# A change to a kernel

A Trainium2 kernel in raw Bass. Each change is traced through the code before it is run; then its result is given, and at the end why.

## The inputs

From the reference program:

~~~python
kernel_name = 'mk_adaln_ffn_d4_seqx_r8_fb1cd3'
~~~

The reference program's inputs, by name, type and shape:

~~~text
x: float32 [4, 256, 256]
fside_BxSxS_0: float32 [4, 256, 256]
cond_512: float32 [4, 64]
L0_cond_w: float32 [256]
L0_cond_u: float32 [256]
L0_ffn_w_gate: float32 [1024, 256]
L0_ffn_w_up: float32 [1024, 256]
L0_ffn_w_down: float32 [256, 1024]
L1_cond_w: float32 [256]
L1_cond_u: float32 [256]
L1_ffn_rw1: float32 [256, 128]
L1_ffn_rw2: float32 [128, 8]
L1_ffn_w1: float32 [8, 256, 1024]
L1_ffn_b1: float32 [8, 1024]
L1_ffn_w2: float32 [8, 1024, 256]
L1_ffn_b2: float32 [8, 256]
L2_cond_w: float32 [256]
L2_cond_u: float32 [256]
L2_ffn_wq_gate: int32 [704, 256]
L2_ffn_s_gate: float32 [704]
L2_ffn_wq_up: int32 [704, 256]
L2_ffn_s_up: float32 [704]
L2_ffn_wq_down: int32 [256, 704]
L2_ffn_s_down: float32 [256]
L3_cond_w: float32 [256]
L3_cond_u: float32 [256]
L3_ffn_ln_w: float32 [256]
L3_ffn_ln_b: float32 [256]
L3_ffn_W1: float32 [1024, 256]
L3_ffn_b1: float32 [1024]
L3_ffn_W2: float32 [256, 1024]
L3_ffn_b2: float32 [256]
~~~

## The kernel

This version passes the check below. Parts that the changes do not touch are left out, as marked.

~~~python
from contextlib import ExitStack
import concourse.bass as bass
from concourse import mybir
P = 128
ALU = mybir.AluOpType
ACT = mybir.ActivationFunctionType
F32 = mybir.dt.float32
F32R = mybir.dt.float32r
BF16 = mybir.dt.bfloat16
I32 = mybir.dt.int32
I16 = mybir.dt.int16
U32 = mybir.dt.uint32
AX = mybir.AxisListType
MAGIC = 1.5 * 2.0 ** 23
def bass_adaln_ffn_stack(nc: bass.Bass, A, out: bass.AP):
    B, S, C = A["x_bsc"].shape[0], 256, 256
    NT = B * S
    T = NT // P
    KC = C // P
# ... lines 20 to 22 left out
    E = A["moe_w1"].shape[0]
# ... lines 24 to 27 left out
    H3 = 1024
    HC3 = H3 // P
    NB = C // 32
    RING = 3
    TILES = (2 * NT + E) // P + E
    with ExitStack() as ctx:
# ... lines 34 to 53 left out
        big = sb("big", [P, 16384])
# ... lines 55 to 60 left out
        identb = sb("identb", [P, P], BF16)
        pick = sb("pick", [P, P], BF16)
        onesf = sb("onesf", [P, P])
        magic = sb("magic", [P, 2])
        w3T = sb("w3T", [P, 2, KC * H3], BF16)
        ps = [ctx.enter_context(nc.psum_tensor(f"bank{i}", [P, 512], F32)) for i in range(8)]
        wgu = big[:, 0:4096].rearrange("p (m k h) -> p m k h", m=2, k=KC)
        wd = big[:, 4096:6144].rearrange("p (c n) -> p c n", c=HC0)
        wgu_t = big[:, 6144:8192].bitcast(BF16).rearrange("p (m k h) -> p m k h", m=2, k=KC)
        wd_t = big[:, 8192:9216].bitcast(BF16).rearrange("p (c n) -> p c n", c=HC0)
        z = big[:, 9216:13312].rearrange("p (t h) -> p t h", t=4)
        q0T = big[:, 13312:14336].bitcast(BF16).rearrange("p (k t) -> p k t", k=KC)
        q2T = [big[:, w:w + 512].bitcast(BF16).rearrange("p (c t) -> p c t", c=HC0) for w in (14336, 14848)]
# ... lines 74 to 76 left out
        dc = [w3T[:, k].bitcast(F32) for k in range(2)]
        r0 = [big[:, 13312:14336], big[:, 14336:15360], yT[:, 0], yT[:, 0]]
        swept = [(df, db, nf, nb), (yT[:, 0], yT[:, 1], big[:, 11264:12288], big[:, 12288:13312])]
        swept += [swept[0], swept[0]]
        gv0 = [gv, big[:, 15360:16384], gv, gv]
        decay0 = [decay, big[:, 9216:9216 + NT + 1], decay, decay]
        silu0 = big[:, 15360:16384].rearrange("p (b n) -> p b n", b=2)
        W2_AT = KC * HI
        EW = W2_AT + IC * C
        hT = [yT[:, k].rearrange("p (c t) -> p c t", c=IC) for k in range(2)]
        W1_AT = RING * EW + NT
        b1r = big[0:E, W1_AT:W1_AT + HI]
        b1s = big[:, W1_AT + W2_AT:W1_AT + W2_AT + IC * TILES].rearrange("p (c j) -> p c j", c=IC)
        w1c = [w3T[:].rearrange("p m n -> p (m n)").bitcast(F32), big[:, W1_AT:W1_AT + W2_AT], y1[:].rearrange("p t c -> p (t c)")]
        gcT = big[0:2 * E, RING * EW:RING * EW + NT]
        yr = [y1[:], g[:, 0].rearrange("p k (a c) -> p (k a) c", c=C)]
# ... lines 93 to 98 left out
        br = scr[:, 6656:7296].bitcast(BF16)
        G = T // 2
        h2T = [big[:, 1536 * j:1536 * (j + 1)].rearrange("p (c t) -> p c t", c=HC2) for j in range(2)]
        silu2 = [big[:, 13824 + 512 * j:14336 + 512 * j] for j in range(3)]
        y3 = [big[:, 3840 + 512 * j:4352 + 512 * j] for j in range(2)]
        res = big[:, 4864:5888].bitcast(BF16).rearrange("p (t c) -> p t c", t=T)
        xh = big[:, 5888:6400].rearrange("p (t c) -> p t c", t=2)
        hb = big[:, 6400:6656].bitcast(BF16).rearrange("p (t c) -> p t c", t=2)
        hq = [big[:, 6656 + 256 * j:6912 + 256 * j].bitcast(BF16).rearrange("p (t c) -> p t c", t=2) for j in range(2)]
        hqT = [big[:, 7168 + 256 * j:7424 + 256 * j].bitcast(BF16).rearrange("p (k t) -> p k t", k=KC) for j in range(2)]
        a3 = [big[:, 7680 + 512 * j:8192 + 512 * j].bitcast(BF16) for j in range(2)]
        gl3 = [big[:, 8704 + 512 * j:9216 + 512 * j].bitcast(BF16) for j in range(2)]
        m3 = big[:, 9728:10752]
# ... lines 112 to 117 stand in the diff
        w3q = v[:].rearrange("p k t -> p (k t)").bitcast(BF16).rearrange("p (m n) -> p m n", m=2)
        r3t = g[:, 1].rearrange("p k t -> p (k t)").rearrange("p (t c) -> p t c", t=T)
        ss = small[:, 0:8]
        amax = small[:, 8:16]
        r_ = small[:, 16:24]
# ... lines 123 to 130 left out
        cb = sb("cb", [2 * E, C])
        xg = sb("xg", [P, 3, C])
        ygT = sb("ygT", [P, 2, KC, P])
        nident = ygT[:, 0, 0]
        yo = sb("yo", [P, 2, C])
        squares0 = [xg[:, j // 2].bitcast(BF16)[:, (j % 2) * C:(j % 2 + 1) * C] for j in range(6)] + \
                   [yo[:, 0].bitcast(BF16)[:, j * C:(j + 1) * C] for j in range(2)]
        zeros = sb("zeros", [P, C])
        tri = sb("tri", [P, P])
        Y1 = nc.dram_tensor("token_rows", (1 + NT, C), F32, kind="Internal").ap()
        YT = nc.dram_tensor("choice_rows", (1 + 2 * NT + E, C), F32, kind="Internal").ap()
# ... lines 142 to 185 left out
        NAMES = """zeroed ld_sgu ld_v ld_small ld_w ld_w3 ld_cb y1_ready y1_tr cum_ready
# ... lines 187 to 192 left out
            down_ready x_l0 sig1 yT_ready rh_ready rh_gelu logits lg_shift lg_exp masks_ready             gate_ready gcT_tr gcT_ready ps1_ready ps2_ready bias_ready l1_done             w3q w3t w3_copy l2_int xt2_tr sig2 y2_ready y2h_ready y2T_ready gu2_ready silu2_ready h2_ready down2 x_l2             r3_tr r3_copy sig3 y3_ready var3 pow3 hq3 hq3_tr hq3T u3_ready a3_ready g3_ready q3_ready
            q3_tr q3T_ready d3_ready ob_ready x_done stored w3_copy2 r3_copy2 bias_added br_ready b1_ready ld_b1 b1_turned b1s_ready w1_ready y1_stored a_ready b_ready rows_ps rows_ready ek_free zero_row""".split()
# ... lines 195 to 197 left out
        ld_yr = [sem(f"ld_yr_{p}") for p in range(G)]
        block = ctx.enter_context(nc.Block())
        HP2 = HC2 // 2
        turns = ["x0"]
        for p in range(G):
            turns += [(p, c, m) for c in range(HP2) for m in range(2)]
            if p == 0:
                turns += ["x1", "x2"]
# ... lines 206 to 211 stand in the diff
            n = turns.index(turn) - 3
            if n < 0:
                return None
            last = turns[n]
            if isinstance(last, str):
                return "sig2", int(last[1]) + 1
            return ("h2_ready" if last[2] else "silu2_ready"), HP2 * last[0] + last[1] + 1
        def tile_cols(i):
            return slice(i * P, (i + 1) * P)
        def down_bank(i):
            return ps[4][:, 0:C] if i == T - 1 else ps[2][:, (i % 2) * C:(i % 2 + 1) * C]
# ... lines 223 to 226 left out
        def transpose_w3(pe, te):
            pe.wait_ge(s["w3q"], 2)
            for b in range(4):
                bank = ps[b][:].bitcast(BF16)
                for j in range(8):
                    if b < 2:
                        src = w3q[:, 0, j * C + b * P:j * C + (b + 1) * P]
                    else:
                        c, k = 4 * (b - 2) + j // 2, j % 2
                        src = w3q[:, 1, k * H3:(k + 1) * H3].rearrange("p (i r) -> p r i", r=HC3)[:, c]
                    ins = te.transpose(bank[:, j * P:(j + 1) * P], src, identb[:])
                ins.then_inc(s["w3t"], 1)
        @block.sync
        def _(sp):
            sp.dma_start(cond[:], A["cond"].unsqueeze(0).to_broadcast([P, B, A["cond"].shape[1]])).then_inc(s["ld_small"], 16)
# ... lines 242 to 251 left out
            sp.dma_start(cb[E:2 * E, :], A["moe_b2"]).then_inc(s["ld_b2"], 16)
            sp.dma_start(sgu, A["s_gu"]).then_inc(s["ld_sgu"], 16)
            sp.wait_ge(s["zeroed"], 1)
            sp.dma_start(Y1[0:1, :], zeros[0:1, :]).then_inc(s["zero_row"], 16)
            sp.wait_ge(s["x_l0"], T)
            sp.dma_start(b1r, A["moe_b1"]).then_inc(s["ld_b1"], 16)
            for e in range(E):
# ... lines 259 to 263 left out
                at = (e % RING) * EW
# ... lines 265 to 271 left out
            sp.dma_start(cb[0:E, :], YT[1 + 2 * NT:1 + 2 * NT + E, :]).then_inc(s["ld_cb"], 16)
            sp.wait_ge(s["ratio_ready"], 4)
            sp.wait_ge(s["ps1_ready"], 2 * TILES)
            for p in range(G):
                for k in range(2):
                    at = 1 + k * NT + 2 * p * P
                    sp.dma_start(yr[k][:, 2 * p:2 * p + 2], YT[at:at + 2 * P, :].rearrange("(t p) c -> p t c", p=P)).then_inc(ld_yr[p], 16)
            out_v = out.rearrange("b (s p) c -> p (b s) c", p=P)
            for i in range(T):
                sp.wait_ge(s["x_done"], i + 1)
# ... lines 282 to 284 left out
        def _(pool):
            gp = nc.gpsimd
            steps = [0]
            def link(ins):
                steps[0] += 1
                ins.then_inc(s["pool_step"], 1)
                pool.wait_ge(s["pool_step"], steps[0])
            gp.memset(zeros[:], 0.0).then_inc(s["zeroed"], 1)
# ... lines 293 to 321 left out
            gp.tensor_copy(identb[:], identf[:]).then_inc(s["consts"], 1)
# ... lines 323 to 335 left out
            def bias_term(n):
                if n == 0:
                    link(gp.memset(pick[:], 0.0))
                    for row in (0, 64, 96):
                        link(gp.memset(pick[row:row + 1, :], 1.0))
                    pool.wait_ge(s["ld_l3rows"], 16 * 5)
                    link(gp.tensor_copy(br, brf))
                elif n == 4:
                    gp.tensor_copy(br[96:P], brf[96:P]).then_inc(s["br_ready"], 1)
                    pool.wait_ge(s["br_ready"], 1)
                elif n == 2:
                    link(gp.tensor_copy(br[64:P], brf[64:P]))
                else:
                    part = slice(64, P) if n == 1 else slice(96, P)
                    link(gp.tensor_tensor(brf[part], brf[part], br[part], ALU.subtract))
            for j in range(TILES + 5):
# ... lines 352 to 356 left out
                if j == 5:
                    pool.wait_ge(s["rowo_ready"], 1)
                if j >= 6:
                    pool.wait_ge(yg_stored[(j - 6) % 2], 16 * ((j - 6) // 2 + 1))
                if j >= TILES:
# ... lines 362 to 368 stand in the diff
                                          in_=yo[:, (j - 5) % 2], in_offset=None).then_inc(yg_stored[(j - 5) % 2], 16)
            for p in range(G):
                power(p, s["var3"], p + 1, r_[:, 2 * p:2 * p + 2], ss[:, 2 * p:2 * p + 2], s["pow3"])
        @block.scalar
        def _(act):
            sc = nc.scalar
            steps = [0]
            def link(ins):
                steps[0] += 1
                ins.then_inc(s["act_step"], 1)
                act.wait_ge(s["act_step"], steps[0])
# ... lines 380 to 390 left out
            def decay_of(n):
                if n >= 2:
                    act.wait_ge(s["swept"], 4 if n == 2 else 12)
                sc.activation(decay0[n], template, ACT.Copy, scale=ew[:, n // KC, n % KC:n % KC + 1]).then_inc(s["decay_ready"], 1)
# ... lines 395 to 401 left out
            def ternary(m):
                src = wgu[:, m] if m < 2 else wd
                dst = wgu_t[:, m] if m < 2 else wd_t
                link(sc.activation(src, src, ACT.Identity, bias=magic[:, 0:1], scale=wscale[:, m:m + 1]))
                sc.activation(dst, src, ACT.Sign, bias=magic[:, 1:2]).then_inc(s["w_ternary"], 1)
# ... lines 407 to 409 left out
            for b in range(B):
                ins = sc.activation(decay[:, b * S + 1:(b + 1) * S], tf[:, 2, b:b + 1].to_broadcast([P, S - 1]), ACT.Copy,
# ... lines 412 to 430 left out
            for b in range(B):
                yb = y0t[:, 2 * b:2 * b + 2]
                sc.activation(yb, yb, ACT.Copy, scale=tf[:, 0, b:b + 1]).then_inc(s["sx_ready"], 1)
# ... lines 434 to 470 left out
            def evict(i):
                for h in range(2):
# ... lines 473 to 475 left out
                    sc.activation(q2T[i % 2][:, 4 * h:4 * h + 4], ps[h][:].rearrange("p (c t) -> p c t", c=4),
                                  ACT.Identity, bias=magic[:, 1:2]).then_inc(s["q2T_ready"], 1)
# ... lines 478 to 499 left out
            for i in range(T):
                act.wait_ge(s["x_l0"], i + 1)
                sc.activation(y1[:, i], x[:, i], ACT.Sigmoid).then_inc(s["sig1"], 1)
            for h in range(2):
                for k in range(KC):
                    act.wait_ge(s["y1_tr"], 2 * h + k + 1)
                    sc.activation(yT[:, k, h * 512:(h + 1) * 512], ps[4 + 2 * h + k][:], ACT.Copy).then_inc(s["yT_ready"], 1)
# ... lines 507 to 513 left out
            def copy_gcT(h):
                act.wait_ge(s["gcT_tr"], h + 1)
                sc.activation(gcT[:, h * 512:(h + 1) * 512], ps[6][0:2 * E, :], ACT.Copy).then_inc(s["gcT_ready"], 1)
            def copy_w1(j):
                at = act.value_load(table[0:1, j:j + 1], min_val=0, max_val=(RING - 1) * EW)
# ... lines 519 to 524 left out
                sc.activation(w1c[j % 3], big[:, bass.ds(at, W2_AT)], ACT.Copy).then_inc(s["w1_ready"], 1)
# ... lines 526 to 528 left out
            sc.activation(b1s, ps[5][:, 0:IC * TILES].rearrange("p (c j) -> p c j", c=IC), ACT.Copy).then_inc(s["b1s_ready"], 1)
            def copy_xT(j):
# ... lines 531 to 533 left out
                sc.activation(ygT[:, j % 2].rearrange("p k t -> p (k t)"), ps[0][:, 0:C], ACT.Copy).then_inc(s["xt_copy"], 1)
            def gelu_tile(j):
                if j >= 2:
                    act.wait_ge(s["ps2_ready"], j - 1)
                for c in range(IC):
                    if c % 4 == 0:
                        act.wait_ge(s["ps1_ready"], 2 * j + c // 4 + 1)
                    ins = sc.activation(hT[j % 2][:, c], ps[1 + 2 * (j % 2) + c // 4][:, (c % 4) * P:(c % 4 + 1) * P], ACT.Gelu,
                                        bias=b1s[:, c, j:j + 1])
                    if c % 4 == 3:
                        ins.then_inc(s["h1_ready"], 1)
            def store_yo(j):
# ... lines 546 to 548 left out
                sc.activation(yo[:, j % 2], ps[5 + 2 * (j % 2)][:, 0:C], ACT.Copy).then_inc(s["yo_ready"], 1)
# ... lines 550 to 553 left out
            def load_w3():
                act.wait_ge(s["ek_free"], 1)
                act.dma_start(w3nat[0].rearrange("p (c k) -> p c k", c=HC3),
                              A["w3a"].rearrange("(p c) k -> p c k", c=HC3)).then_inc(s["ld_w3"], 16)
# ... lines 558 to 563 left out
            def load_rows():
                act.wait_ge(s["ratio_ready"], 4)
                for dst, n in ((sdrow, "s_down"), (lnw, "ln_w"), (lnb, "ln_b"), (brf[:, 0:H3], "b3a"), (brf[:, H3:H3 + C], "b3b")):
                    act.dma_start(dst, A[n].unsqueeze(0).to_broadcast([P, A[n].shape[0]])).then_inc(s["ld_l3rows"], 16)
            for j in range(TILES):
                if j == 15:
                    load_w3()
                elif j == 17:
                    load_rows()
                elif j == 18:
                    load_l2()
                gelu_tile(j)
                if j == TILES - 1:
                    sc.preload_act_table(ACT.Sigmoid)
# ... lines 578 to 586 left out
            for b in range(2, 4):
                act.wait_ge(s["w3t"], b + 1)
                sc.activation(w3T[:, 1, (b - 2) * 1024:(b - 1) * 1024], ps[b][:].bitcast(BF16), ACT.Copy).then_inc(s["w3_copy2"], 1)
            for b in range(2, 4):
                act.wait_ge(s["r3_tr"], b + 1)
                sc.activation(r3t[:, 2 * b:2 * b + 2].rearrange("p t c -> p (t c)"), ps[4 + b][:], ACT.Copy).then_inc(s["r3_copy2"], 1)
            def sigmoid_l2(p):
                act.wait_ge(s["xt2_tr"], p + 1)
                sc.activation(yT[:, :, 256 * p:256 * (p + 1)], bank_of(f"x{p}")[:].rearrange("p (k t) -> p k t", k=KC),
                              ACT.Sigmoid).then_inc(s["sig2"], 1)
            def head_y2(p):
# ... lines 598 to 600 left out
                sc.activation(y2r[:, p % 2, 0], yT[:, :, 256 * p:256 * (p + 1)], ACT.Copy).then_inc(s["y2h_ready"], 1)
            def sigmoid_l3(p):
                act.wait_ge(s["x_l2"], p + 1)
                if p >= 2:
                    act.wait_ge(s["y3_ready"], p - 1)
                sc.activation(y3[p % 2], x[:, 2 * p:2 * p + 2].rearrange("p t c -> p (t c)"), ACT.Sigmoid).then_inc(s["sig3"], 1)
            def silu_l2(p, c):
# ... lines 608 to 611 left out
                for j in range(2):
                    ins = sc.activation(silu2[n % 3][:, 256 * j:256 * j + 256], bank_of((p, c, 0))[:, 256 * j:256 * j + 256], ACT.Silu,
                                        scale=sgu[:, 0, 2 * c + j:2 * c + j + 1])
                ins.then_inc(s["silu2_ready"], 1)
            def copy_hqT(p):
# ... lines 617 to 628 stand in the diff
                sc.activation(gl3[i % 2], a3[i % 2], ACT.Gelu_apprx_tanh).then_inc(s["g3_ready"], 1)
            def copy_q3T(i):
                act.wait_ge(s["q3_tr"], i + 1)
                if i >= 2:
# ... lines 633 to 643 stand in the diff
            sc.preload_act_table(ACT.Silu)
            for p in range(G + 2):
                if 1 <= p <= G:
# ... lines 647 to 652 stand in the diff
                    silu_l2(p, 0)
                if p >= 2:
                    copy_q3T(2 * p - 4)
                if p < G:
                    silu_l2(p, 1)
                if p >= 2:
                    copy_ob(2 * p - 4)
                if p >= 1 and p + 1 < G:
                    head_y2(p + 1)
                if p < G:
                    silu_l2(p, 2)
                if p == 0:
# ... lines 665 to 676 stand in the diff
        def _(dve):
            ve = nc.vector
            steps = [0]
            def link(ins):
                steps[0] += 1
                ins.then_inc(s["dve_step"], 1)
                dve.wait_ge(s["dve_step"], steps[0])
# ... lines 684 to 806 left out
            ve.tensor_scalar(ss, ss, 1.0 / C, 1e-6, ALU.mult, ALU.add).then_inc(s["stat_tok"], 1)
# ... lines 808 to 909 left out
            ve.tensor_tensor(lg, l_ps, rmax.unsqueeze(2).to_broadcast([P, T, E]), ALU.subtract).then_inc(s["lg_shift"], 1)
# ... lines 911 to 948 left out
            for k in range(2):
                c = slice(k * T, (k + 1) * T)
                ve.tensor_tensor(in_slot[:, c], iota_r[:].unsqueeze(1).to_broadcast([P, T, P]),
                                 slot_of[:, 1, c].unsqueeze(2).to_broadcast([P, T, P]), ALU.is_equal).then_inc(s["a_ready"], 1)
# ... lines 953 to 993 left out
            for m in range(2):
                w3v = w3nat[m].rearrange("p (n j) -> p n j", j=32)
                half = ex_w[m][:, 1].unsqueeze(2).to_broadcast([P, 64, 32])
# ... lines 997 to 1000 left out
                ve.tensor_tensor(w3q[:, m].rearrange("p (n j) -> p n j", j=32), w3v, half, ALU.subtract).then_inc(s["w3q"], 1)
# ... lines 1002 to 1009 left out
            ve.tensor_tensor(qd, qd, sdrow.unsqueeze(1).to_broadcast([P, HC2, C]), ALU.mult).then_inc(s["l2_int"], 1)
            for b in range(2):
                dve.wait_ge(s["w3t"], b + 1)
                ve.tensor_copy(w3T[:, 0, b * 1024:(b + 1) * 1024], ps[b][:].bitcast(BF16)).then_inc(s["w3_copy"], 1)
# ... lines 1014 to 1017 left out
            ve.tensor_copy(b1t.rearrange("p (r i) -> p r i", r=HC3),
                           br[:, 0:H3].rearrange("p (i r) -> p r i", r=HC3)).then_inc(s["b1_ready"], 1)
            def pair(w, p):
                return w[:, 2 * p:2 * p + 2].rearrange("p t c -> p (t c)")
            def combine(p):
                dve.wait_ge(s["bias_ready"], p + 1)
                ve.tensor_tensor(pair(x, p), pair(x, p), ps[bias_banks[p]][:], ALU.add).then_inc(s["bias_added"], 1)
                for i in (2 * p, 2 * p + 1):
                    dve.wait_ge(ld_yr[p], 32)
                    dve.wait_ge(s["bias_added"], p + 1)
                    link(ve.scalar_tensor_tensor(x[:, i], yr[0][:, i], top[:, 0, i:i + 1], x[:, i], ALU.mult, ALU.add))
                    ve.scalar_tensor_tensor(x[:, i], yr[1][:, i], top[:, 1, i:i + 1], x[:, i], ALU.mult, ALU.add).then_inc(s["l1_done"], 1)
# ... lines 1030 to 1047 left out
            def add_l2(p):
                dve.wait_ge(s["down2"], p + 1)
                dve.wait_ge(s["l1_done"], 2 * p + 2)
                ve.tensor_tensor(pair(x, p), pair(x, p), ps[3][:], ALU.add).then_inc(s["x_l2"], 1)
            def norm_stats(p):
# ... lines 1053 to 1055 left out
                ve.tensor_tensor(pair(res, p), y3[p % 2], pair(r3t, p), ALU.mult).then_inc(s["y3_ready"], 1)
# ... lines 1057 to 1064 left out
            def norm_apply(p):
                for t in range(2):
                    ins = ve.scalar_tensor_tensor(xh[:, t], res[:, 2 * p + t], mv3[:, 2 * p + t, 0:1], lnw, ALU.subtract, ALU.mult)
# ... lines 1068 to 1074 left out
            def norm_scales(p):
# ... lines 1076 to 1081 left out
                ve.tensor_scalar(hinverse.bitcast(I16), bits, -1.0 / 65536, 260.0 * 128, ALU.mult, ALU.add)
                link(ve.tensor_scalar(hunit.bitcast(I16), bits, 1.0 / 65536, -6.0 * 128, ALU.mult, ALU.add))
            def norm_quant(p):
                hb3 = hb.rearrange("p t (n j) -> p (t n) j", j=32)
                link(ve.tensor_tensor(hb3, hb3, hinverse.unsqueeze(2).to_broadcast([P, 16, 32]), ALU.mult))
                link(ve.tensor_scalar(hb.bitcast(I16), hb, 127.0, None, ALU.min))
                if p >= 2:
                    dve.wait_ge(s["hq3_tr"], p - 1)
                ve.tensor_tensor(hq[p % 2].rearrange("p t (n j) -> p (t n) j", j=32), hb3.bitcast(I16),
                                 hunit.unsqueeze(2).to_broadcast([P, 16, 32]), ALU.mult).then_inc(s["hq3"], 1)
                dve.wait_ge(s["hq3"], p + 1)
            unit = ex3[:, 1:3].rearrange("p m n -> p (m n)").bitcast(BF16)[:, 0:P]
            inverse = ex3[:, 1:3].rearrange("p m n -> p (m n)").bitcast(BF16)[:, P:2 * P]
            by_block = [P, 32, 4]
            def gelu_scales(i):
                dve.wait_ge(s["g3_ready"], i + 1)
                top3 = ex3[:, 0, 0:32]
                link(ve.tensor_reduce(top3, gl3[i % 2].rearrange("p (r n q) -> p n r q", r=HC3, q=4), AX.XY, ALU.max, apply_absolute_value=True))
                link(ve.tensor_scalar(top3.bitcast(I32), top3.bitcast(I32), 0x7F800000, None, ALU.bitwise_and))
                link(ve.tensor_scalar(top3, top3, 2.0 ** -120, None, ALU.max))
                bits = top3.bitcast(I32).unsqueeze(2).to_broadcast(by_block)
                ve.tensor_scalar(inverse.bitcast(I16).rearrange("p (n q) -> p n q", q=4), bits, -1.0 / 65536, 260.0 * 128, ALU.mult, ALU.add)
                link(ve.tensor_scalar(unit.bitcast(I16).rearrange("p (n q) -> p n q", q=4), bits, 1.0 / 65536, -6.0 * 128, ALU.mult, ALU.add))
            def gelu_quant(i):
                t = m3[:, 0:512].bitcast(BF16)
                t3 = t.rearrange("p (r i) -> p r i", r=HC3)
                g3 = gl3[i % 2].rearrange("p (r i) -> p r i", r=HC3)
                link(ve.tensor_tensor(t3, g3, inverse.unsqueeze(1).to_broadcast([P, HC3, P]), ALU.mult))
                link(ve.tensor_scalar(t.bitcast(I16), t, 127.0, None, ALU.min))
                if i >= 2:
                    dve.wait_ge(s["q3_tr"], i - 1)
# ... lines 1113 to 1140 stand in the diff
                    gate_l2(p, 1)
                if 1 <= p <= G:
                    norm_scales(p - 1)
                if p < G:
                    gate_l2(p, 2)
                if p >= 1 and p + 1 < G:
# ... lines 1147 to 1166 stand in the diff
        def _(pe):
            te = nc.tensor
            def add_up(bank, n, part, of_den, tiles):
                k = n % KC
                plus, minus = ((g[:, n // KC, k], ek[:, k]) if of_den else (gv0[n], ekv[:, k]))
# ... lines 1172 to 1174 left out
                elif part == 1:
# ... lines 1176 to 1178 left out
                src, unit = ((minus, nident), (plus, identf[:]), (fwd, identf[:]), (bwd, identf[:]))[part]
                for i in tiles:
                    at = i - tiles[0]
                    ins = te.matmul(ps[bank + at // 4][:, (at % 4) * P:(at % 4 + 1) * P], src[:, tile_cols(i)], unit,
                                    start=(part == 0 and at % 4 == 0), stop=(part == 3 and at % 4 == 3))
                if part == 3:
                    ins.then_inc(s["den_ps" if of_den else "num_ps"], 1)
            def add_all(bank, n, of_den, tiles=tuple(range(T))):
                for part in range(4):
                    add_up(bank, n, part, of_den, tiles)
# ... lines 1189 to 1192 left out
            te.matmul(ps[7][:, 0:3], onesf[:], wsum, start=True, stop=True).then_inc(s["wabs_sum"], 1)
# ... lines 1194 to 1201 left out
            def gate_up(i, h):
# ... lines 1203 to 1206 left out
                for m in range(2):
                    for k in range(KC):
                        ins = te.matmul(ps[6 + m - 2 * (n % 2)][:], q0T[:, k, tile_cols(i)],
                                        wgu_t[:, m, k, h * 512:(h + 1) * 512], start=(k == 0), stop=(k == KC - 1))
                ins.then_inc(s["gu_ready"], 1)
            def turn_y0(q):
                for i in (2 * q, 2 * q + 1):
                    pe.wait_ge(s["q_magic"], i + 1)
                    for k in range(KC):
                        ins = te.transpose(ps[4 + (q + 2) % 4][:, k * 256 + (i % 2) * P:k * 256 + (i % 2 + 1) * P],
                                           y0t[:, i, k * P:(k + 1) * P], identf[:])
                ins.then_inc(s["q_tr"], 1)
            def turn(i):
                pe.wait_ge(s["q2_magic"], i + 1)
                for h in range(2):
                    if i >= 1:
                        pe.wait_ge(s["q2T_ready"], 2 * i - 1 + h)
                    for c in range(4):
                        ins = te.transpose(ps[h][:, c * P:(c + 1) * P], z[:, i % 4, (4 * h + c) * P:(4 * h + c + 1) * P], identf[:])
                    ins.then_inc(s["q2_tr"], 1)
            def down(i):
                pe.wait_ge(s["q2T_ready"], 2 * i + 2)
                if i >= 2:
                    pe.wait_ge(s["x_l0"], 2 * (i // 2))
# ... lines 1231 to 1236 stand in the diff
            pe.wait_ge(s["w_ternary"], 3)
            gate_up(0, 0)
            turn_y0(2)
            turn_y0(3)
            gate_up(0, 1)
# ... lines 1242 to 1246 left out
            for p in range(1, T // 2):
# ... lines 1248 to 1254 left out
                elif p == 2:
# ... lines 1256 to 1279 left out
            def ratio_to_tokens(l, bank, dst_sem):
# ... lines 1281 to 1293 left out
            for h in range(2):
                pe.wait_ge(s["yT_ready"], 2 * h + 2)
                for k in range(KC):
                    ins = te.matmul(ps[h][:], rw1[:, k], yT[:, k, h * 512:(h + 1) * 512], start=(k == 0), stop=(k == KC - 1))
                ins.then_inc(s["rh_ready"], 1)
            for i in range(T):
                pe.wait_ge(s["rh_gelu"], i // 4 + 1)
                ins = te.matmul(ps[2][:, i * E:(i + 1) * E], hrT[:, tile_cols(i)], rw2[:], start=True, stop=True)
            ins.then_inc(s["logits"], 1)
            pe.wait_ge(s["masks_ready"], 1)
            te.matmul(ps[3][:, 0:T * E], tri[:], msum, start=True, stop=True)
            te.matmul(ps[3][:, T * E:2 * T * E], onesf[:], msum, start=True, stop=True)
            te.matmul(ps[7][:, 0:2 * T * E], onesf[:], small[:, 320:448], start=True, stop=True).then_inc(s["cum_ready"], 1)
            pe.wait_ge(s["b_ready"], 1)
            for n in range(2 * T):
                pe.wait_ge(s["a_ready"], n // T + 1)
                ins = te.matmul(ps[6][:, 0:2 * TILES], in_slot[:, n], holds[:, n].rearrange("p m j -> p (m j)"),
                                start=(n == 0), stop=(n == 2 * T - 1))
            ins.then_inc(s["rows_ps"], 1)
            def turn_gates(h):
# ... lines 1314 to 1318 left out
                for i in range(4):
                    ins = te.transpose(ps[6][0:2 * E, i * P:(i + 1) * P], gc[:, 4 * h + i].rearrange("p m e -> p (m e)"), identf[:])
                ins.then_inc(s["gcT_tr"], 1)
            def x_transpose(j):
# ... lines 1323 to 1325 left out
                for k in range(KC):
                    ins = te.transpose(ps[0][:, k * P:(k + 1) * P], xg[:, j % 3, k * P:(k + 1) * P], identf[:])
                ins.then_inc(s["xt_ready"], 1)
            def down_tile(j, at):
# ... lines 1330 to 1332 left out
                for c in range(IC):
                    ins = te.matmul(ps[5 + 2 * (j % 2)][:, 0:C], hT[j % 2][:, c], big[:, bass.ds(at + (W2_AT + c * C), C)],
                                    start=(c == 0), stop=(c == IC - 1))
                ins.then_inc(s["ps2_ready"], 1)
            pe.wait_ge(s["table_ready"], 1)
            pe.wait_ge(s["ld_b1"], 16)
# ... lines 1339 to 1345 stand in the diff
                pe.wait_ge(s["w1_ready"], j + 1)
                pe.wait_ge(s["xt_copy"], j + 1)
                if j >= 2:
                    pe.wait_ge(s["h1_ready"], 2 * (j - 1))
                for c in range(IC):
                    for k in range(KC):
                        ins = te.matmul(ps[1 + 2 * (j % 2) + c // 4][:, (c % 4) * P:(c % 4 + 1) * P],
# ... lines 1353 to 1361 left out
                before = at
            down_tile(TILES - 1, before)
            transpose_w3(pe, te)
            pe.wait_ge(s["ratio_ready"], 4)
            pe.wait_ge(s["yo_ready"], TILES)
            ratio_to_tokens(3, 4, s["r3_tr"])
            pe.wait_ge(s["w3_copy"], 2)
# ... lines 1369 to 1381 stand in the diff
                    of, count = freed(f"x{p}")
                    pe.wait_ge(s[of], count)
                for k in range(KC):
                    for t in range(2):
                        ins = te.transpose(bank_of(f"x{p}")[:, k * 256 + t * P:k * 256 + (t + 1) * P],
                                           x[:, 2 * p + t, k * P:(k + 1) * P], identf[:])
                ins.then_inc(s["xt2_tr"], 1)
            def gate_up_l2(p, c, m):
                if freed((p, c, m)):
                    of, count = freed((p, c, m))
                    pe.wait_ge(s[of], count)
                for part in range(2):
                    if c == 0 and m == 0:
                        pe.wait_ge(s["y2T_ready" if part else "y2h_ready"], p + 1)
                    for j in range(2):
                        for k in range(KC):
                            ins = te.matmul(bank_of((p, c, m))[:, j * 256:(j + 1) * 256], qgu[:, m, k, (2 * c + j) * P:(2 * c + j + 1) * P],
                                            y2r[:, p % 2, part, k], start=(part == 0 and j == 0 and k == 0),
                                            stop=(part == 1 and j == 1 and k == KC - 1))
                ins.then_inc(s["gu2_ready"], 1)
            def down_l2(p, t):
                pe.wait_ge(s["h2_ready"], HP2 * (p + 1))
                if p >= 1:
                    pe.wait_ge(s["x_l2"], p)
                for c in range(HC2):
                    ins = te.matmul(ps[3][:, t * C:(t + 1) * C], h2T[p % 2][:, c, t * P:(t + 1) * P], qd[:, c],
                                    start=(c == 0), stop=(c == HC2 - 1))
                if t:
                    ins.then_inc(s["down2"], 1)
            def norm_to_channels(p):
                pe.wait_ge(s["hq3"], p + 1)
                if p >= 1:
                    pe.wait_ge(s["q3T_ready"], 2 * p - 1)
                for k in range(KC):
                    for t in range(2):
                        ins = te.transpose(ps[6][:].bitcast(BF16)[:, k * 256 + t * P:k * 256 + (t + 1) * P],
                                           hq[p % 2][:, t, k * P:(k + 1) * P], identb[:])
                ins.then_inc(s["hq3_tr"], 1)
            def up_l3(i):
                pe.wait_ge(s["hq3T"], i // 2 + 1)
                for h in range(2):
                    if i >= 1:
                        pe.wait_ge(s["a3_ready"], 2 * i - 1 + h)
                    elif h == 0:
                        pe.wait_ge(s["b1_ready"], 1)
                    for k in range(KC):
                        te.matmul(ps[4 + h][:], hqT[i // 2 % 2][:, k, (i % 2) * P:(i % 2 + 1) * P],
                                  w3T[:, 0, k * H3 + h * 512:k * H3 + (h + 1) * 512], start=(k == 0), stop=False)
                    te.matmul(ps[4 + h][:], pick[:], b1t[:, h * 512:(h + 1) * 512], start=False, stop=True).then_inc(s["u3_ready"], 1)
            def turn_l3(i):
                pe.wait_ge(s["q3_ready"], i + 1)
                if i == 0 or i % 2 and i + 1 < T:
                    pe.wait_ge(s["hq3T"], (i + 3) // 2)
                else:
                    pe.wait_ge(s["q3T_ready"], i)
                for c in range(HC3):
                    ins = te.transpose(ps[6][:].bitcast(BF16)[:, c * P:(c + 1) * P], q3[i % 2][:, c * P:(c + 1) * P], identb[:])
                ins.then_inc(s["q3_tr"], 1)
            def down_l3(i):
                pe.wait_ge(s["q3T_ready"], i + 1)
                if i >= 1:
                    pe.wait_ge(s["ob_ready"], i)
                else:
                    pe.wait_ge(s["bias_added"], G)
# ... lines 1446 to 1453 stand in the diff
                if p < G:
                    gate_up_l2(p, 0, 0)
                    gate_up_l2(p, 0, 1)
                if p >= 2:
# ... lines 1458 to 1483 stand in the diff
    import concourse.bacc as bacc
    from concourse.bass_utils import run_bass_kernel_spmd as run
    a = {k: np.asarray(w) for k, w in inputs.items()}
    B, S, C = a["x"].shape
    def cols(w):
        return np.moveaxis(w.reshape(*w.shape[:-1], -1, 128), -1, 0)
    def pad_last(w, n):
        return np.concatenate([w, np.zeros((*w.shape[:-1], n - w.shape[-1]), w.dtype)], -1)
    hq = -(-a["L2_ffn_s_gate"].shape[0] // 128) * 128
    arrays = {
        "x_bsc": a["x"],
        "xT": a["x"].reshape(B * S, C).T,
        "kT": a["fside_BxSxS_0"].reshape(B * S, C).T,
# ... lines 1497 to 1521 left out
    A = {n[3:]: nc.dram_tensor(n, w.shape, mybir.dt.from_np(w.dtype), kind="ExternalInput").ap()
         for n, w in arrays.items()}
    out = nc.dram_tensor("out_x", (B, S, C), F32, kind="ExternalOutput").ap()
# ... lines 1525 to 1527 left out
~~~

## The check

Each version is built for the chip and then run in the instruction-level simulator with its race detector on. The run must end, and the outputs must be finite and agree with the reference within bounds. A version can fail by a data race, a semaphore race, a deadlock, NaN or inf, wrong values, a read of memory that it has not written, or a refusal by the build. The simulator fills memory that was never written with NaN and refuses most reads of bytes that still belong to an earlier tile.

## Change 1, to the kernel above

~~~diff
--- before.py
+++ after.py
@@ -112,6 +112,7 @@
         q3 = [big[:, 10752 + 512 * j:11264 + 512 * j].bitcast(BF16) for j in range(2)]
         q3T = [big[:, 11776 + 512 * j:12288 + 512 * j].bitcast(BF16).rearrange("p (c t) -> p c t", c=HC3) for j in range(2)]
         ob = [big[:, 12800 + 128 * j:12928 + 128 * j].bitcast(BF16) for j in range(2)]
+        ob_pair = big[:, 12800:13056].bitcast(BF16)
         ob2 = big[:, 13056:13184].bitcast(BF16)
         b1t = big[:, 13312:13824].bitcast(BF16)
         w3nat = [ek[:].rearrange("p k t -> p (k t)"), ekv[:].rearrange("p k t -> p (k t)")]
@@ -206,6 +207,7 @@
             elif p + 2 < G:
                 turns += [f"x{p + 2}"]
         bias_banks = (3, 4, 5, 7)
+        last_bank = (ps[6], ps[3])
         def bank_of(turn):
             return ps[turns.index(turn) % 3]
         def freed(turn):
@@ -362,7 +364,9 @@
                     if j == TILES:
                         for b in range(3):
                             pool.wait_ge(ld_xg[b], 16 * (TILES // 3))
-                    bias_term(j - TILES)
+                        bias_term(0)
+                    if j < TILES + 4:
+                        bias_term(j - TILES + 1)
                 if j >= 5:
                     pool.wait_ge(s["yo_ready"], j - 4)
                     gp.indirect_dma_start(out=YT, out_offset=bass.IndirectOffsetOnAxis(ap=rowo[:, j - 5:j - 4], axis=0),
@@ -617,12 +621,13 @@
                 act.wait_ge(s["hq3_tr"], p + 1)
                 sc.activation(hqT[p % 2], ps[6][:].bitcast(BF16)[:, 0:512].rearrange("p (k t) -> p k t", k=KC),
                               ACT.Copy).then_inc(s["hq3T"], 1)
+            def copy_u3(i):
+                for h in range(2):
+                    act.wait_ge(s["u3_ready"], 2 * i + h + 1)
+                    if i >= 2:
+                        act.wait_ge(s["g3_ready"], i - 1)
+                    sc.activation(a3[i % 2][:, h * 512:(h + 1) * 512], ps[4 + h][:], ACT.Copy).then_inc(s["a3_ready"], 1)
             def gelu_l3(i):
-                for h in range(2):
-                    n = 2 * i + h
-                    act.wait_ge(s["u3_ready"], n + 1)
-                    ins = sc.activation(a3[i % 2][:, h * 512:(h + 1) * 512], ps[4 + h][:], ACT.Copy)
-                    ins.then_inc(s["a3_ready"], 1)
                 act.wait_ge(s["a3_ready"], 2 * i + 2)
                 if i >= 2:
                     act.wait_ge(s["q3_ready"], i - 1)
@@ -633,11 +638,16 @@
                     act.wait_ge(s["d3_ready"], i - 1)
                 sc.activation(q3T[i % 2], ps[6][:].bitcast(BF16).rearrange("p (c t) -> p c t", c=HC3),
                               ACT.Copy).then_inc(s["q3T_ready"], 1)
+            def copy_last(h):
+                act.wait_ge(s["q3_tr"], T + h)
+                act.wait_ge(s["d3_ready"], T - 2)
+                sc.activation(q3T[(T - 1) % 2][:, 4 * h:4 * h + 4], last_bank[h][:].bitcast(BF16)[:, 0:4 * P].rearrange("p (c t) -> p c t", c=4),
+                              ACT.Copy).then_inc(s["q3T_ready"], 1)
             def copy_ob(i):
                 act.wait_ge(s["d3_ready"], i + 1)
                 if i >= 2:
                     act.wait_ge(s["x_done"], i - 1)
-                sc.activation(ob[i % 2], ps[7][:, 0:C], ACT.Copy).then_inc(s["ob_ready"], 1)
+                sc.activation(ob[(i + 1) % 2], ps[7][:, 0:C], ACT.Copy).then_inc(s["ob_ready"], 1)
             act.wait_ge(s["ld_sgu"], 16)
             sigmoid_l2(0)
             head_y2(0)
@@ -647,6 +657,8 @@
                     sigmoid_l3(p - 1)
                 if p >= 1 and p + 1 < G:
                     sigmoid_l2(p + 1)
+                if 1 <= p < G:
+                    sc.preload_act_table(ACT.Silu)
                 if p >= 3:
                     copy_ob(2 * p - 5)
                 if p < G:
@@ -665,12 +677,23 @@
                     sigmoid_l2(1)
                     head_y2(1)
                 if 1 <= p <= G:
+                    sc.preload_act_table(ACT.Gelu_apprx_tanh)
+                if 2 <= p <= G:
+                    gelu_l3(2 * p - 3)
+                if 1 <= p <= G:
                     copy_hqT(p - 1)
-                    sc.preload_act_table(ACT.Gelu_apprx_tanh)
+                    copy_u3(2 * p - 2)
                     gelu_l3(2 * p - 2)
-                if p >= 2:
+                if 1 <= p < G:
+                    sc.preload_act_table(ACT.Sigmoid)
+                if p == G + 1:
+                    copy_last(0)
+                    copy_last(1)
+                elif p >= 2:
                     copy_q3T(2 * p - 3)
                 if 1 <= p <= G:
+                    copy_u3(2 * p - 1)
+                if p == G:
                     gelu_l3(2 * p - 1)
             copy_ob(T - 1)
         @block.vector
@@ -1113,28 +1136,41 @@
                 ve.tensor_tensor(q3[i % 2].rearrange("p (r i) -> p r i", r=HC3), t3.bitcast(I16),
                                  unit.unsqueeze(1).to_broadcast([P, HC3, P]), ALU.mult).then_inc(s["q3_ready"], 1)
                 dve.wait_ge(s["q3_ready"], i + 1)
+            def last_quant(h):
+                half = slice(4 * h, 4 * h + 4)
+                i = T - 1
+                t = m3[:, 0:512].bitcast(BF16)[:, 512 * h:512 * h + 512]
+                t3 = t.rearrange("p (r i) -> p r i", r=4)
+                link(ve.tensor_tensor(t3, gl3[i % 2].rearrange("p (r i) -> p r i", r=HC3)[:, half],
+                                      inverse.unsqueeze(1).to_broadcast([P, 4, P]), ALU.mult))
+                link(ve.tensor_scalar(t.bitcast(I16), t, 127.0, None, ALU.min))
+                dve.wait_ge(s["q3_tr"], i - 1)
+                ve.tensor_tensor(q3[i % 2].rearrange("p (r i) -> p r i", r=HC3)[:, half], t3.bitcast(I16),
+                                 unit.unsqueeze(1).to_broadcast([P, 4, P]), ALU.mult).then_inc(s["q3_ready"], 1)
+            def finish_pair(i):
+                dve.wait_ge(s["ob_ready"], i + 2)
+                at = slice(i, i + 2)
+                link(ve.tensor_tensor(ob_pair, ob_pair, res[:, at].rearrange("p t c -> p (t c)"), ALU.add))
+                ve.tensor_tensor(x[:, at].rearrange("p t c -> p (t c)"), x[:, at].rearrange("p t c -> p (t c)"), ob_pair,
+                                 ALU.add).then_inc(s["x_done"], 2)
+                dve.wait_ge(s["x_done"], i + 2)
             def finish_tile(i):
                 dve.wait_ge(s["ob_ready"], i + 1)
-                link(ve.tensor_tensor(ob2, ob[i % 2], res[:, i], ALU.add))
+                link(ve.tensor_tensor(ob2, ob[(i + 1) % 2], res[:, i], ALU.add))
                 ve.tensor_tensor(x[:, i], x[:, i], ob2, ALU.add).then_inc(s["x_done"], 1)
                 dve.wait_ge(s["x_done"], i + 1)
             dve.wait_ge(s["ld_sgu"], 16)
             combine(0)
             scale_y2(0)
             rest_y2(0)
+            combine(1)
             for p in range(G + 2):
-                if 1 <= p <= G:
-                    add_l2(p - 1)
-                if 3 <= p <= G:
-                    finish_tile(2 * p - 5)
                 if 1 <= p <= G:
                     norm_stats(p - 1)
                 if p >= 1 and p + 1 < G:
                     scale_y2(p + 1)
                 if p < G:
                     gate_l2(p, 0)
-                if p == 0:
-                    combine(1)
                 if 1 <= p <= G:
                     norm_apply(p - 1)
                 if p < G:
@@ -1147,20 +1183,28 @@
                     rest_y2(p + 1)
                 if 1 <= p <= G:
                     norm_quant(p - 1)
-                if 2 <= p <= G:
-                    finish_tile(2 * p - 4)
+                if 3 <= p <= G:
+                    finish_pair(2 * p - 5)
+                elif p == 2:
+                    finish_tile(0)
                 if p >= 2:
                     gelu_scales(2 * p - 3)
-                if p >= 2:
+                if p == G + 1:
+                    last_quant(0)
+                    last_quant(1)
+                elif p >= 2:
                     gelu_quant(2 * p - 3)
-                if 1 <= p <= G:
-                    gelu_scales(2 * p - 2)
-                    gelu_quant(2 * p - 2)
                 if p == 0:
                     scale_y2(1)
                     rest_y2(1)
                 if p + 2 < G:
                     combine(p + 2)
+                if 1 <= p <= G:
+                    gelu_scales(2 * p - 2)
+                if p < G:
+                    add_l2(p)
+                if 1 <= p <= G:
+                    gelu_quant(2 * p - 2)
             for i in range(T - 3, T):
                 finish_tile(i)
         @block.tensor
@@ -1231,6 +1275,9 @@
                 for c in range(HC0):
                     ins = te.matmul(down_bank(i), q2T[i % 2][:, c], wd_t[:, c], start=(c == 0), stop=(c == HC0 - 1))
                 ins.then_inc(s["down_ready"], 1)
+            def keep_clock(bank, n):
+                for _ in range(n):
+                    te.matmul(ps[bank][:], identb[:], zeros[:].bitcast(BF16), start=True, stop=True)
             low, high = (0, 1, 2, 3), (4, 5, 6, 7)
             turn_y0(0)
             turn_y0(1)
@@ -1339,7 +1386,9 @@
             for c in range(IC):
                 ins = te.matmul(ps[5][:, c * TILES:(c + 1) * TILES], b1r[:, c * P:(c + 1) * P], of_tile[0:E, :], start=True, stop=True)
             ins.then_inc(s["b1_turned"], 1)
+            keep_clock(3, 3)
             x_transpose(0)
+            keep_clock(3, 2)
             before = None
             for j in range(TILES):
                 at = pe.value_load(table[0:1, j:j + 1], min_val=0, max_val=(RING - 1) * EW)
@@ -1369,13 +1418,14 @@
             pe.wait_ge(s["w3_copy2"], 2)
             pe.wait_ge(s["r3_copy"], 2)
             pe.wait_ge(s["r3_copy2"], 2)
+            keep_clock(6, 8)
             pe.wait_ge(s["ld_b2"], 16)
             pe.wait_ge(s["ld_cb"], 16)
             pe.wait_ge(s["gcT_ready"], 2)
-            for i in range(T):
-                ins = te.matmul(ps[bias_banks[i // 2]][:, (i % 2) * C:(i % 2 + 1) * C], gcT[:, tile_cols(i)], cb[:], start=True, stop=True)
-                if i % 2:
-                    ins.then_inc(s["bias_ready"], 1)
+            def bias(p):
+                for i in (2 * p, 2 * p + 1):
+                    ins = te.matmul(ps[bias_banks[p]][:, (i % 2) * C:(i % 2 + 1) * C], gcT[:, tile_cols(i)], cb[:], start=True, stop=True)
+                ins.then_inc(s["bias_ready"], 1)
             def x_to_channels(p):
                 pe.wait_ge(s["l1_done"], 2 * p + 2)
                 if freed(f"x{p}"):
@@ -1446,8 +1496,27 @@
                 for c in range(HC3):
                     te.matmul(ps[7][:, 0:C], q3T[i % 2][:, c], w3T[:, 1, c * C:(c + 1) * C], start=(c == 0), stop=False)
                 te.matmul(ps[7][:, 0:C], pick[:], br[:, H3:H3 + C], start=False, stop=True).then_inc(s["d3_ready"], 1)
+            def turn_last(h):
+                pe.wait_ge(s["q3_ready"], T + h)
+                pe.wait_ge(s["q3T_ready"], T - 1)
+                if h:
+                    pe.wait_ge(s["x_l2"], G)
+                for c in range(4):
+                    ins = te.transpose(last_bank[h][:].bitcast(BF16)[:, c * P:(c + 1) * P],
+                                       q3[(T - 1) % 2][:, (4 * h + c) * P:(4 * h + c + 1) * P], identb[:])
+                ins.then_inc(s["q3_tr"], 1)
+            def down_last():
+                pe.wait_ge(s["ob_ready"], T - 1)
+                for c in range(HC3):
+                    if c % 4 == 0:
+                        pe.wait_ge(s["q3T_ready"], T + c // 4)
+                    te.matmul(ps[7][:, 0:C], q3T[(T - 1) % 2][:, c], w3T[:, 1, c * C:(c + 1) * C], start=(c == 0), stop=False)
+                te.matmul(ps[7][:, 0:C], pick[:], br[:, H3:H3 + C], start=False, stop=True).then_inc(s["d3_ready"], 1)
+            for p in range(G):
+                bias(p)
             x_to_channels(0)
             pe.wait_ge(s["l2_int"], 1)
+            keep_clock(6, 9)
             for p in range(G + 2):
                 if p >= 1 and p + 1 < G:
                     x_to_channels(p + 1)
@@ -1458,26 +1527,35 @@
                     turn_l3(2 * p - 4)
                 if p < G:
                     gate_up_l2(p, 1, 0)
+                    gate_up_l2(p, 1, 1)
+                if p >= G:
+                    keep_clock(0, 3)
                 if p >= 2:
                     down_l3(2 * p - 4)
                 if p < G:
-                    gate_up_l2(p, 1, 1)
                     gate_up_l2(p, 2, 0)
                     gate_up_l2(p, 2, 1)
-                if 1 <= p <= G:
-                    norm_to_channels(p - 1)
-                    up_l3(2 * p - 2)
                 if p == 0:
                     x_to_channels(1)
                 if p < G:
                     down_l2(p, 0)
-                if p >= 2:
+                if p == G:
+                    keep_clock(0, 16)
+                if 1 <= p <= G:
+                    norm_to_channels(p - 1)
+                    up_l3(2 * p - 2)
+                if p < G:
+                    down_l2(p, 1)
+                if p == G + 1:
+                    keep_clock(0, 8)
+                    turn_last(0)
+                    turn_last(1)
+                    down_last()
+                elif p >= 2:
                     turn_l3(2 * p - 3)
                 if 1 <= p <= G:
                     up_l3(2 * p - 1)
-                if p < G:
-                    down_l2(p, 1)
-                if p >= 2:
+                if 2 <= p <= G:
                     down_l3(2 * p - 3)
 def kernel(**inputs):
     import numpy as np
~~~

### Trace

1. The hunks, in order, each with what it touches.
- `ob_pair = big[:, 12800:13056]` is a bf16 view over both `ob` slots. `last_bank = (ps[6], ps[3])`.
- ACT: `copy_u3` is split from `gelu_l3`. `copy_last(h)` is new. `copy_ob` parity becomes `(i+1)%2`. Odd gelus are delayed, and table preloads are added.
- DVE: `last_quant`, `finish_pair` (`x_done` +2) and new `finish_tile` parity. `combine(1)` is hoisted and `add_l2(p)` moves to trip p.
- PE: `keep_clock` on banks 3, 6 and 0. `bias(p)`, `turn_last` and `down_last` are new. The loop is reordered.

2. Sizes. The freed-bank and tile code gives T=8, G=4, HP2=3. Each `ob` slot is 128 fp32 words, or 256 bf16. `ob_pair` is 256 words, or 512 bf16, ending at 13056 where `ob2` starts. `ob[0]` and `ob[1]` are adjacent.

3. Pool terms. At j=TILES, terms 0 and 1 run. At TILES+1 to TILES+3, terms 2, 3 and 4 run. At TILES+4, none. Each of 0 to 4 runs once, in order, and term 4 increments `br_ready`. Term 0 still waits for `ld_l3rows` at 80, issued in ACT's trip 17. Closed.

4. Are the bytes of `keep_clock` legal and ready? `zeros` is [128,256] fp32, so the bitcast is [128,512] bf16, and one 512-column fp32 output fills one bank. Before the first call, PE waits `ld_b1` at 16. SP issues that DMA after `sp.wait_ge(s["zeroed"], 1)`, so the memset is ordered. `identb` is Pool's, under `consts`.

5. Bank 3 in the first calls. It held the `tri` and `onesf` counts. PE has passed `b_ready`, both `a_ready` and `table_ready`, which come from DVE's use of those counts. The exact readers are left out. Tile 1 writes bank 3 later with no printed DVE wait of its own. No printed line shows a late reader.

6. Bank 6 calls. The first follows `r3_copy2` at 2, so ACT's copy of banks 6 and 7 is finished. The second, before the loop, meets no reader. `norm_to_channels(0)` comes later on PE.

7. Bank 0 calls. The turns are x0=0, p0=1..6, x1=7, x2=8, p1=9..14, x3=15, p2=16..21, p3=22..27. Bank 0's last user is turn 27, (3,2,1), freed by `h2_ready` 12. `down_l2(3,0)` waits for 12 on PE before p=4, so the calls at p=4 and 5 are clear.

8. Bias banks 3, 4, 5, 7. `down_l2(0,0)` overwrites 3 after `h2_ready` 3, later than `combine(0)`, whose `bias_added` DVE waits on. `up_l3(0)` overwrites 4 and 5 after `hq3T` 1. That follows `norm_quant(0)` in DVE's trip 1, and `combine(1)` and `combine(2)` precede it. `down_l3(0)` waits for `bias_added` 4, which `combine(3)` gives in DVE's trip 1, while PE needs it in trip 2.

9. Deadlock at p=0? DVE runs the gates, `scale_y2(1)`, `combine(2)` and `add_l2(0)`, which needs `down2` 1. PE reaches `down_l2(0,1)` after x1, needing `l1_done` 4 (the hoisted `combine(1)`) and `h2_ready` 2 and 3. ACT's `sigmoid_l2(1)` needs only x1. No cycle.

10. p=1. ACT's `sigmoid_l3(0)` has `x_l2` 1. PE does `down_l2(1,0)`, `norm_to_channels(0)`, `up_l3(0)`, `down_l2(1,1)`, `up_l3(1)`. DVE waits `g3_ready` 1 in `gelu_scales(0)`, met by `copy_u3(0)` and `gelu_l3(0)`; then `add_l2(1)` finds `down2` 2. ACT's `copy_u3(1)` gets `u3_ready` 3 and 4.

11. p=2. ACT runs `gelu_l3(1)`, `copy_hqT(1)`, `copy_u3(2)` (needs `g3_ready` 1), `gelu_l3(2)` (needs `q3_ready` 1), then `copy_q3T(1)`. DVE's tile 1 quantisation needs `g3_ready` 2, available before `copy_hqT`. PE's `turn_l3(1)` needs `q3_ready` 2 and follows `down_l2(2,1)`, so `add_l2(2)` is fed. `copy_u3(3)` needs `g3_ready` 2. Trip 3 is alike: `turn_l3(3)` needs `q3_ready` 4, from `gelu_quant(3)`, which follows `gelu_l3(3)`.

12. p=4. `down_l3(4)` needs `ob_ready` 4: `copy_ob(3)` needs `d3_ready` 4 from trip 3 and `x_done` 2. `gelu_l3(5)`, `copy_u3(6)` (`g3_ready` 5), `gelu_l3(6)` (`q3_ready` 5), `copy_q3T(5)`, `copy_u3(7)` (`g3_ready` 6) and `gelu_l3(7)` (`q3_ready` 6) all have earlier producers.

13. Output slots. Tile 0 goes to slot 1, tile 1 to 0, tile 2 to 1, tile 3 to 0, tile 4 to 1. `x_done` runs 1, 3, 5, 6, 7, 8. `copy_ob(2)` waits for 1, after slot 1's tile 0 is read. `copy_ob(3)` waits for 2, so 3 satisfies it after pair (1,2). `copy_ob(4)` waits for 3, `copy_ob(5)` for 4 and gets 5, `copy_ob(7)` for 6. `finish_pair(1)` waits `ob_ready` 3, so slots 0,1 hold tiles 1,2 in `res[:, 1:3]` order. The final loop does 5, 6, 7.

14. Is x ready for the pairs? `finish_pair(1)` in trip 3 follows `norm_stats(1)`, ordered behind ACT's sigmoid, which waited `x_l2` 2. `finish_pair(3)` follows pair 2 likewise. SP stores wait for i+1, and a jump only delays a store.

15. Is `.then_inc(s["x_done"], 2)` legal? The overview page of the Trainium skill says compute semaphores increment by 1, and every printed compute increment in the passing code is 1. It does not say that a larger amount is refused by a build. The values themselves work. This stays a risk of refusal without a printed line that confirms it.

16. Last tile. `last_quant(0/1)` raises `q3_ready` to 8 and 9, using disjoint halves of `t` and `q3`, after `q3_tr` 6 frees `q3[1]`. `turn_last` waits T+h = 8, 9. `q3T_ready` 7 frees bank 6, and `x_l2` 4 frees bank 3. `q3_tr` becomes 8 and 9, matching `copy_last`. `d3_ready` 6 frees `q3T[1]`. `down_last` waits `q3T_ready` 8 and 9 and `ob_ready` 7 for bank 7, which `copy_ob(6)` gives before `copy_last`.

17. Bank 6 between writers: `norm_to_channels(p)` waits `q3T_ready` 2p-1, odd `turn_l3` waits `hq3T`, even ones wait `q3T_ready` i. The PE order norm, turn odd, turn even is kept.

18. Weighing: the counts, banks and slots close on every traced trip. The riskiest new accesses are `turn_last(1)` on bank 3, closed by `pe.wait_ge(s["x_l2"], G)`, and the paired slot reads, closed by `ob_ready` i+2. The increment of 2 and bank 3's unseen DVE readers are the remaining doubts. The forecast is a pass.

Verdict before the run: it passes the check (chance of passing: 80 in 100).

### Result

The version passed the check. It also gave the right result on a Trainium2 chip.

## Why change 1 passed

A near version failed with a data race:

~~~text
PsumBankConflict: PSUM bank conflict (core 0): Activation READ(bank6) and the earlier PE WRITE(bank6) both use PSUM bank 6, partitions 0-31, and nothing orders them: the earlier instruction is PE instruction #1707 and engine Activation is only synchronized with PE instructions through #1703.
Prior Instruction I-6536 :  PE Matmult out=[dt.bfloat16@bank6_set+896:[[1024, 128], [1, 128]]] in=[dt.bfloat16@identb_set:[[128, 128], [1, 128]], dt.bfloat16@big_set+23424:[[32768, 128], [1, 128]]] start_tensor_calc=True stop_tensor_calc=True is_transpose=True tile_size=(128, 128) tile_position=(0, 0)  update:S[q3_tr]++1
[cut]
~~~

From that version to this one:

~~~diff
--- before.py
+++ after.py
@@ -208,4 +208,5 @@
                 turns += [f"x{p + 2}"]
         bias_banks = (3, 4, 5, 7)
+        last_bank = (ps[6], ps[3])
         def bank_of(turn):
             return ps[turns.index(turn) % 3]
@@ -641,6 +642,5 @@
                 act.wait_ge(s["q3_tr"], T + h)
                 act.wait_ge(s["d3_ready"], T - 2)
-                c = slice(4 * h, 4 * h + 4)
-                sc.activation(q3T[(T - 1) % 2][:, c], ps[6][:].bitcast(BF16).rearrange("p (c t) -> p c t", c=HC3)[:, c],
+                sc.activation(q3T[(T - 1) % 2][:, 4 * h:4 * h + 4], last_bank[h][:].bitcast(BF16)[:, 0:4 * P].rearrange("p (c t) -> p c t", c=4),
                               ACT.Copy).then_inc(s["q3T_ready"], 1)
             def copy_ob(i):
@@ -1500,6 +1500,9 @@
                 pe.wait_ge(s["q3_ready"], T + h)
                 pe.wait_ge(s["q3T_ready"], T - 1)
-                for c in range(4 * h, 4 * h + 4):
-                    ins = te.transpose(ps[6][:].bitcast(BF16)[:, c * P:(c + 1) * P], q3[(T - 1) % 2][:, c * P:(c + 1) * P], identb[:])
+                if h:
+                    pe.wait_ge(s["x_l2"], G)
+                for c in range(4):
+                    ins = te.transpose(last_bank[h][:].bitcast(BF16)[:, c * P:(c + 1) * P],
+                                       q3[(T - 1) % 2][:, (4 * h + c) * P:(4 * h + c + 1) * P], identb[:])
                 ins.then_inc(s["q3_tr"], 1)
             def down_last():
~~~

The tightest place is the last tile, transposed in two halves so that ACT can copy half 0 while PE is still turning half 1. `last_bank = (ps[6], ps[3])` keeps these accesses apart. `copy_last(0)` waits `q3_tr` 8 and reads only bank 6, and `turn_last(1)` writes only bank 3.

The near version put both halves in bank 6, at disjoint columns. Nothing made `turn_last(1)` wait for `copy_last(0)`, because its `q3T_ready` wait of T - 1 = 7 was already met. The message shows this. The PE write is at `bank6_set+896`, which is column block 7, the last transpose of half 1, instruction #1707. Activation was synchronized only through #1703, four transposes earlier, the end of half 0. The reader is therefore likely `copy_last(0)`.

The deciding rule is on the PSUM page of the Trainium skill: two engines must be kept apart by bank and quadrant, disjoint columns included. The message enforces the same rule.

Bank 3's previous reader is `add_l2(3)`. `pe.wait_ge(s["x_l2"], G)` holds the write until that read is done. `copy_last(1)` waits `q3_tr` 9. Bank 6 is free for half 0 after `copy_q3T(6)`, through `q3T_ready` 7.

The trace in hindsight. The forecast was right. Step 16 decided it: its counts 8 and 9, `q3T_ready` 7, `x_l2` 4 and `d3_ready` 6 all recount. It left one risk unasked: ACT reading half 0 while PE writes half 1. The bank split closes that. Step 17 is inexact at one tile: `turn_l3(0)` waits `hq3T` 1, not `q3T_ready` 0, because of `if i == 0 or i % 2 and i + 1 < T`. Its conclusion stands, since that wait covers `copy_hqT(0)`, the previous reader of bank 6. 

Step 5 rested on left-out readers of bank 3; the race detector reported none. Step 15's doubt is settled: the build takes `.then_inc(s["x_done"], 2)` and the chip ran it correctly, although the skill overview says compute semaphores increment by 1. The code's waits on `x_done` hold with the jumps to 3 and 5.

To carry over. When a transpose and its evacuation are split into halves that overlap on PE and ACT, check that each half has its own PSUM bank or that the second write waits for the first read; disjoint columns of one bank are not enough. For the borrowed bank, find its last reader and the wait that covers it.
